# A change to a kernel

A Trainium2 kernel in raw Bass. Each change is traced through the code before it is run; then its result is given, and at the end why.

## The inputs

From the reference program:

~~~python
kernel_name = 'mk_adj_ffn_d1_adj_r2_2343b5'
~~~

The reference program's inputs, by name, type and shape:

~~~text
x: float32 [2048, 512]
adj: float32 [2048, 2048]
L0_gnn_W: float32 [8, 512, 64]
L0_gnn_a1: float32 [8, 64]
L0_gnn_a2: float32 [8, 64]
L0_gnn_W1: float32 [256, 512]
L0_gnn_b1: float32 [256]
L0_gnn_W2: float32 [128, 256]
L0_gnn_b2: float32 [128]
L0_gnn_W3: float32 [256, 128]
L0_gnn_b3: float32 [256]
L0_gnn_W4: float32 [512, 256]
L0_gnn_b4: float32 [512]
L0_ffn_gate_W: float32 [512, 8]
L0_ffn_gate_b: float32 [8]
L0_ffn_expert_W: float32 [8, 512, 512]
L0_ffn_expert_b: float32 [8, 512]
~~~

## The kernel

This version passes the check below. Parts that the changes do not touch are left out, as marked.

~~~python
from contextlib import ExitStack
import concourse.bass as bass
from concourse import mybir
ALU = mybir.AluOpType
ACT = mybir.ActivationFunctionType
AX = mybir.AxisListType
F32 = mybir.dt.float32
F32R = mybir.dt.float32r
BF16 = mybir.dt.bfloat16
RMAX = bass.bass_isa.ReduceOp.max
P = 128
N = 2048
F = 512
H = 8
D = 64
DX = D + 1
NT = N // P
KF = F // P
CH = 512
NC = N // CH
TC = CH // P
E = 8
# ... lines 23 to 25 left out
F1, F2, F3 = 256, 128, 256
ALPHA = 0.2
LN_EPS = 1e-5
# ... lines 29 to 40 stand in the diff
            return whole.enter_context(nc.semaphore(name))
        carried = sem("carried")
# ... lines 43 to 51 stand in the diff
        steep_d = sb(attention, "steep_d", [P, NT, H])
        s_rows3 = sb(attention, "s_rows3", [96, N], BF16)
        pick = sb(attention, "pick", [96, H + 1, P], BF16)
        adj_in = sb(attention, "adj_in", [P, 2, CH])
        rows = adj_bf[0:2 * H, 1].rearrange("p t i -> p (t i)").bitcast(F32)[:, 0:N]
        with ExitStack() as st:
            xs = sb(st, "xs", [P, NT, F])
            xt_hi = sb(st, "xt_hi", [P, 2, KF, CH], F32R)
            xt_lo = sb(st, "xt_lo", [P, 2, KF, CH], F32R)
# ... lines 61 to 87 left out
            with nc.Block() as block:
# ... lines 89 to 178 left out
                def _(pe):
                    pe.wait_ge(id_in, 16)
                    def turn(k):
                        for u in range(TC):
                            pe.wait_ge(xn_done, k * TC + u + 1)
                            for f in range(KF):
                                mm = pe.transpose(p_x[:, f, u * P:(u + 1) * P],
                                                  xn[:, u, f * P:(f + 1) * P], id_sb[:])
                                if u == TC - 1:
                                    mm.then_inc(xt_done, 1)
                    def products(k, b, first):
# ... lines 190 to 192 left out
                        for n, (l, r) in enumerate([(wa_hi, xt_hi), (wa_hi, xt_lo), (wa_lo, xt_hi)]):
                            for f in range(KF):
                                mm = pe.matmul(p_rows[:], l[:, f, :], r[:, b, f, :], start=(n + f == 0), stop=(n == 2 and f == KF - 1))
# ... lines 196 to 225 left out
            ones = sb(st, "ones", [P, P])
# ... lines 227 to 332 left out
        RB = 2
        HT = NG * TC
        with ExitStack() as st:
# ... lines 336 to 348 left out
            DXX = 2 * PARTS * DX
# ... lines 350 to 355 left out
            with nc.Block() as block:
# ... lines 357 to 391 left out
                def _(act):
                    act.sem_inc(relu_done, 2 * NG * JG)
                    def body(n, c, h, hb, cb):
                        act.wait_ge(s_ready, n + 1)
                        for g in range(NG):
                            act.wait_ge(m1_used, n * NG + g + 1)
                            act.wait_ge(m0_ready, n * NG + g + 1)
                            for j in range(JG):
                                t = g * JG + j
                                act.activation(m1[:, g, j, :], p_s[:, hb, :], ACT.Relu, scale=STEEP,
                                               bias=steep_d[:, t, bass.ds(h, 1)]).then_inc(relu_done, 1)
                    heads(act, body)
                @block.vector
                def _(dve):
# ... lines 406 to 413 left out
                    def body(n, c, h, hb, cb):
                        dve.wait_ge(conv_done, c * (NT // 2) + 1)
                        for g in range(NG):
                            edges = adj_bf[:, cb, g * JG:(g + 1) * JG, :]
                            dve.wait_ge(relu_done, (n * NG + g) * JG + (2 * NG + 1) * JG)
                            dve.tensor_tensor(m1[:, g], m1[:, g], edges, ALU.min).then_inc(m1_ready, 1)
                            dve.wait_ge(tiles_done, (n * NG + g) * TC + TC)
                            dve.wait_ge(m1_ready, n * NG + g + 1)
                            dve.tensor_tensor(m0[:, g % RB], edges, m1[:, g], ALU.subtract).then_inc(m0_ready, 1)
                            if g == 0:
                                evacuate(n, hb)
# ... lines 425 to 427 left out
                def _(pe):
# ... lines 429 to 434 left out
                    def body(n, c, h, hb, cb):
                        for g in range(NG):
                            if g == 1:
                                pe.wait_ge(relu_done, n * NG * JG + 2 * NG * JG)
                                pe.matmul(p_s[:, 1 - hb, :], pick[:, bass.ds(h + 1, 1), :].rearrange("p a c -> p (a c)"),
                                          s_rows3[:, bass.ds(c * CH, CH)], start=True, stop=True).then_inc(s_ready, 1)
                            pe.wait_ge(m1_ready, n * NG + g + 1)
                            for i in range(TC):
                                if g == 0:
                                    pe.wait_ge(acc_read, n * TC + i + 1)
                                for j in range(JG):
                                    mm = pe.matmul(p_acc[:, i, 0:DXX // 2], m1[:, g, j, i * P:(i + 1) * P],
                                                   uv[:, g * JG + j, bass.ds(h, 1), 0].rearrange("p a k d -> p (a k d)"),
                                                   start=(g == 0 and j == 0), stop=False, skip_group_check=True)
                            mm.then_inc(m1_used, 1)
                            pe.wait_ge(m0_ready, n * NG + g + 1 + NG)
                            for i in range(TC):
                                for j in range(JG):
                                    mm = pe.matmul(p_acc[:, i, DXX // 2:DXX], m0[:, g % RB, j, i * P:(i + 1) * P],
                                                   uv[:, g * JG + j, bass.ds(h, 1), 1].rearrange("p a k d -> p (a k d)"),
                                                   start=False, stop=(g == NG - 1 and j == JG - 1), skip_group_check=True)
                                mm.then_inc(tiles_done, 1)
                    heads(pe, body)
# ... lines 458 to 466 stand in the diff
            for name, src, k, m_ in layers:
                cut[name] = (sb(st, name + "_hi", [P, k // P, m_], F32R), sb(st, name + "_lo", [P, k // P, m_], F32R))
            b1_sb, b2_sb, b3_sb = sb(st, "b1_sb", [P, F1 // P]), sb(st, "b2_sb", [P, F2 // P]), sb(st, "b3_sb", [P, F3 // P])
            b4_sb = sb(st, "b4_sb", [P, F])
            h_sb = sb(st, "h_sb", [P, TC, F])
            e_sb = sb(st, "e_sb", [P, TC, F])
            et_hi = sb(st, "et_hi", [P, KF, CH], F32R)
            et_lo = sb(st, "et_lo", [P, KF, CH], F32R)
# ... lines 475 to 483 left out
            p_t = ps(st, "p_t", [P, KF, CH])
            p_m = ps(st, "p_m", [P, 4, CH])
# ... lines 486 to 491 left out
            xb_s, x2_s, stat_s, mean_s, var_s, rstd_s = (
                sem("xb_s"), sem("x2_s"), sem("stat_s"), sem("mean_s"), sem("var_s"), sem("rstd_s"))
            xn2_s, turned2, n_hi, n_lo, g_done, g_out = (
                sem("xn2_s"), sem("turned2"), sem("n_hi"), sem("n_lo"), sem("g_done"), sem("g_out"))
            raw, at = {}, 0
# ... lines 497 to 500 left out
            def spare(c):
                return num[:, c * TC:(c + 1) * TC].rearrange("p t h d -> p (t h d)")[:, 0:TC * F].rearrange("p (t f) -> p t f", f=F)
            def steps(stage_parts):
                for k in range(NC + 2):
                    for lag, part in stage_parts:
                        if 0 <= k - lag < NC:
                            part(k - lag)
            with nc.Block() as block:
                @block.sync
                def _(sp):
                    for i, (name, src, k, m_) in enumerate(layers):
                        sp.dma_start(raw[name], src.rearrange("(k p) m -> p k m", p=P)).then_inc(raw_in[i], 16)
# ... lines 513 to 521 stand in the diff
                    pool.memset(eps[:], LN_EPS).then_inc(half_s, 1)
                    pool.wait_ge(b_in, 64)
                    pool.wait_ge(half_s, 2)
                    def residual(c):
                        pool.wait_ge(xb_in[c], 16)
                        pool.tensor_tensor(spare(c), spare(c), b4_sb[:].unsqueeze(1).broadcast_to([P, TC, F]), ALU.add).then_inc(xb_s, 1)
                    def deviation(c):
                        pool.wait_ge(mean_s, TC * (c + 1))
                        pool.tensor_tensor(rstd[:], mv[:, :, 1], eps[:], ALU.add).then_inc(var_s, 1)
# ... lines 531 to 534 left out
                def _(dve):
                    for i, (name, src, k, m_) in enumerate(layers):
                        dve.wait_ge(raw_hi, i + 1)
                        dve.tensor_tensor(cut[name][1][:], raw[name], cut[name][0][:].bitcast(F32), ALU.subtract).then_inc(raw_lo, 1)
                    def heads_out(c):
# ... lines 540 to 544 left out
                        dve.tensor_tensor(h_sb[:].rearrange("p t (h d) -> p t h d", h=H), mine[:, :, :, 0:D],
                                          rden[:].unsqueeze(3).broadcast_to([P, TC, H, D]), ALU.mult).then_inc(h_step, 1)
                        dve.wait_ge(h_step, c * 5 + 2)
                        dve.tensor_scalar(e_sb[:], h_sb[:], 0.0, None, ALU.min).then_inc(h_step, 1)
                    def elu(c):
                        dve.wait_ge(exp_s, c + 1)
                        dve.scalar_tensor_tensor(h_sb[:], h_sb[:], 0.0, e_sb[:], ALU.max, ALU.add).then_inc(h_step, 1)
                        dve.wait_ge(h_step, c * 5 + 4)
                        dve.tensor_scalar(h_sb[:], h_sb[:], -1.0, None, ALU.add).then_inc(h_step, 1)
                    def enc_lo(c):
                        for f in range(KF):
                            dve.wait_ge(e_hi, c * KF + f + 1)
                            dve.tensor_tensor(et_lo[:, f, :], p_t[:, f, :], et_hi[:, f, :].bitcast(F32), ALU.subtract).then_inc(e_lo, 1)
                    def hidden_lo(c, first, slots):
                        for n, slot in enumerate(slots, first):
                            dve.wait_ge(y_act, c * 10 + 2 * n + 2)
                            dve.tensor_tensor(y_lo[:, slot, :], y_f[:, slot, :], y_hi[:, slot, :].bitcast(F32), ALU.subtract).then_inc(y_cut, 1)
                    def layer_out(c):
# ... lines 563 to 569 stand in the diff
                        for i in range(TC):
                            dve.wait_ge(stat_s, c * TC + i + 1)
                            dve.bn_aggr(mv[:, i, :], stats[:, i, :]).then_inc(mean_s, 1)
                    def norm(c):
                        dve.wait_ge(rstd_s, c + 1)
                        for i in range(TC):
                            dve.tensor_scalar(spare(c)[:, i, :], x2[:, c * TC + i, :], mv[:, i, 0:1], rstd[:, i:i + 1],
                                              ALU.subtract, ALU.mult).then_inc(xn2_s, 1)
# ... lines 578 to 586 stand in the diff
                def _(act):
                    for i, (name, src, k, m_) in enumerate(layers):
                        act.wait_ge(raw_in[i], 16)
                        act.activation(cut[name][0][:], raw[name], ACT.Copy).then_inc(raw_hi, 1)
# ... lines 591 to 594 left out
                    def enc_hi(c):
                        for f in range(KF):
                            act.wait_ge(turned, c * KF + f + 1)
                            act.activation(et_hi[:, f, :], p_t[:, f, :], ACT.Copy).then_inc(e_hi, 1)
                    hidden = [(0, b1_sb[:, 0:1], 0), (1, b1_sb[:, 1:2], 1), (2, b2_sb[:, 0:1], 0),
                              (0, b3_sb[:, 0:1], 0), (1, b3_sb[:, 1:2], 1)]
                    def relu(c, which):
                        for n in which:
                            bank, bias, slot = hidden[n]
                            act.wait_ge(mm_done, c * 9 + (5 if n == 3 else n + 1))
                            act.activation(y_f[:, slot, :], p_m[:, bank, :], ACT.Relu, bias=bias).then_inc(y_act, 1)
                            act.activation(y_hi[:, slot, :], p_m[:, bank, :], ACT.Relu, bias=bias).then_inc(y_act, 1)
# ... lines 607 to 619 stand in the diff
                    def product(dst, name, o, k, hi, lo):
                        w_h, w_l = cut[name]
                        for n, (l, r) in enumerate([(w_h, hi), (w_l, hi), (w_h, lo)]):
                            for f in range(k):
                                mm = pe.matmul(dst, l[:, f, o * P:(o + 1) * P], r[:, f, :], start=(n + f == 0), stop=(n == 2 and f == k - 1))
                        return mm
                    def turn(src, done):
                        for f in range(KF):
                            for i in range(TC):
                                mm = pe.transpose(p_t[:, f, i * P:(i + 1) * P], src[:, i, f * P:(f + 1) * P], id_sb[:])
                            mm.then_inc(done, 1)
                    def turn_enc(c):
                        pe.wait_ge(h_step, c * 5 + 5)
                        if c >= 2:
                            pe.wait_ge(n_lo, (c - 1) * KF)
                        turn(h_sb, turned)
# ... lines 636 to 646 stand in the diff
                        for o in range(F3 // P):
                            product(p_m[:, o, :], "w3", o, 1, y_hi, y_lo).then_inc(mm_done, 1)
                    def layer4(c):
                        pe.wait_ge(y_cut, c * 5 + 5)
                        if c:
                            pe.wait_ge(g_out, c)
                        w_h, w_l = cut["w4"]
# ... lines 654 to 660 stand in the diff
                        pe.wait_ge(xn2_s, (c + 1) * TC)
                        if c + 1 < NC:
                            pe.wait_ge(e_lo, (c + 2) * KF)
                        turn(spare(c), turned2)
                    def gate(c):
# ... lines 666 to 733 stand in the diff
                    def step(ins):
# ... lines 735 to 813 stand in the diff
    head_pick = np.zeros((96, H + 1, P), np.float32)
# ... lines 815 to 820 stand in the diff
        "w": np.asarray(L0_gnn_W).transpose(1, 0, 2).reshape(F, H * D),
        "a1": np.asarray(L0_gnn_a1).reshape(-1), "a2": np.asarray(L0_gnn_a2).reshape(-1),
        "w1": np.asarray(L0_gnn_W1).T, "b1": np.asarray(L0_gnn_b1).reshape(-1, P).T,
        "w2": np.asarray(L0_gnn_W2).T, "b2": np.asarray(L0_gnn_b2).reshape(-1, P).T,
        "w3": np.asarray(L0_gnn_W3).T, "b3": np.asarray(L0_gnn_b3).reshape(-1, P).T,
        "w4": np.asarray(L0_gnn_W4).T, "b4": np.asarray(L0_gnn_b4),
        "gate_w": np.asarray(L0_ffn_gate_W), "gate_b": np.asarray(L0_ffn_gate_b),
        "expert_w": np.asarray(L0_ffn_expert_W), "expert_b": np.asarray(L0_ffn_expert_b),
# ... lines 829 to 834 stand in the diff
    for name, a in arrays.items():
        a = np.ascontiguousarray(a)
        feeds["in_" + name] = a
        aps.append(nc.dram_tensor("in_" + name, a.shape, mybir.dt.from_np(a.dtype), kind="ExternalInput").ap())
# ... lines 839 to 842 left out
~~~

## The check

Each version is built for the chip and then run in the instruction-level simulator with its race detector on. The run must end, and the outputs must be finite and agree with the reference within bounds. A version can fail by a data race, a semaphore race, a deadlock, NaN or inf, wrong values, a read of memory that it has not written, or a refusal by the build. The simulator fills memory that was never written with NaN and refuses most reads of bytes that still belong to an earlier tile. The race detector takes semaphore waits and drains, with what follows from them, as order. Queue order serves between TensorE's matmuls and transposes, except in the row-tile case below; on another engine it does not order a compute instruction's write after an earlier compute instruction's read, whatever the distance. It also counts as data races, when nothing orders them, two engines on one PSUM bank and 32-partition quadrant, reads included; two matmuls from different row tiles of one tiling mode into one bank and quadrant; and two Pool instructions in which different Q7 cores both read or both write the same 16 partitions, the cores being counted from each operand's start partition. A wait on an engine's compute instruction covers its earlier compute instructions. Most reads of SBUF or PSUM bytes last written under another tensor's name are refused, padding included.

## Change 1, to the kernel above

~~~diff
--- before.py
+++ after.py
@@ -29,12 +29,14 @@
 GATE_EPS = 1e-4
 W_THRES = 0.1
 TOPK = 2
+NS = (TOPK * N + E * (P - 1)) // P
+XR = 3
 STEEP = float(2 ** 64)
 def layer_kernel(nc, x, adj_t, w, a1, a2, w1, b1, w2, b2, w3, b3, w4, b4,
-                 gate_w, gate_b, expert_w, expert_b, ident, head_pick, before, out):
+                 gate_w, gate_b, expert_w, expert_b, ident, head_pick, before, route, prefix, out):
     with ExitStack() as whole:
-        def sb(stack, name, shape, dt=F32):
-            return stack.enter_context(nc.sbuf_tensor(name, shape, dt))
+        def sb(stack, name, shape, dt=F32, side=None):
+            return stack.enter_context(nc.sbuf_tensor(name, shape, dt, side=side))
         def ps(stack, name, shape, dt=F32):
             return stack.enter_context(nc.psum_tensor(name, shape, dt))
         def sem(name):
@@ -43,9 +45,12 @@
         id_sb = sb(whole, "id_sb", [P, P])
         x_tiles = x.rearrange("(t p) f -> p t f", p=P)
         out_tiles = out.rearrange("(t p) f -> p t f", p=P)
+        xn2_d = nc.dram_tensor("xn2_d", (N, F), F32).ap()
+        y_d = nc.dram_tensor("y_d", (NS * P, F), F32).ap()
         adj_tiles = adj_t.rearrange("(t p) i -> p t i", p=P)
-        num = sb(whole, "num", [P, NT, H, DX])
-        colsum = sb(whole, "colsum", [P, H, DX])
+        sums_kept = ExitStack()
+        num = sb(sums_kept, "num", [P, NT, H, DX], side="right")
+        colsum = sb(sums_kept, "colsum", [P, H, DX], side="right")
         attention = ExitStack()
         scale = sb(attention, "scale", [P, NT, H, 2])
         adj_bf = sb(attention, "adj_bf", [P, 2, NT, CH], BF16)
@@ -458,9 +463,14 @@
         attention.close()
         late = ExitStack()
         x2 = sb(late, "x2", [P, NT, F])
-        x2t_hi = sb(late, "x2t_hi", [P, KF, N], F32R)
-        x2t_lo = sb(late, "x2t_lo", [P, KF, N], F32R)
-        sc = sb(late, "sc", [P, NT, E])
+        scores = sb(late, "scores", [P, NT, E])
+        route_sb = sb(late, "route_sb", [P, P + NS + 1 + NT + 1])
+        prefix_sb = sb(late, "prefix_sb", [P, 2, P], BF16)
+        gb_sb = sb(late, "gb_sb", [P, E])
+        tri = sb(late, "tri", [P, E * E])
+        raw_kept = ExitStack()
+        ew_raw = sb(raw_kept, "ew_raw", [P, E, KF, F])
+        ew_in, small_in, xn2_out = sem("ew_in"), sem("small_in"), sem("xn2_out")
         with ExitStack() as st:
             layers = [("w1", w1, F, F1), ("w2", w2, F1, F2), ("w3", w3, F2, F3), ("w4", w4, F3, F), ("gate", gate_w, F, E)]
             cut = {}
@@ -513,9 +523,18 @@
                     for dst, src in ((b1_sb, b1), (b2_sb, b2), (b3_sb, b3)):
                         sp.dma_start(dst[:], src).then_inc(b_in, 16)
                     sp.dma_start(b4_sb[:], b4.partition_broadcast(P)).then_inc(b_in, 16)
-                    for c in range(NC):
+                    for dst, src in ((gb_sb[:], gate_b.partition_broadcast(P)), (tri[:], before.partition_broadcast(P)),
+                                     (route_sb[:], route), (prefix_sb[:].rearrange("p a c -> p (a c)"), prefix)):
+                        sp.dma_start(dst, src).then_inc(small_in, 16)
+                    def load(c):
                         sp.wait_ge(h_step, c * 5 + 2)
                         sp.dma_start(spare(c), x_tiles[:, c * TC:(c + 1) * TC, :]).then_inc(xb_in[c], 16)
+                        for e in range(c * E // NC, (c + 1) * E // NC):
+                            sp.dma_start(ew_raw[:, e], expert_w[e].rearrange("(k p) f -> p k f", p=P)).then_inc(ew_in, 16)
+                    def store_norm(c):
+                        sp.wait_ge(xn2_s, (c + 1) * TC)
+                        sp.dma_start(xn2_d.rearrange("(t p) f -> p t f", p=P)[:, c * TC:(c + 1) * TC, :], spare(c)).then_inc(xn2_out, 16)
+                    steps([(0, load), (2, store_norm)])
                 @block.gpsimd
                 def _(pool):
                     pool.memset(half[:], -0.5).then_inc(half_s, 1)
@@ -563,7 +582,7 @@
                         dve.wait_ge(xb_s, c + 1)
                         for i in range(TC):
                             dve.wait_ge(mm_done, c * 9 + 6 + i)
-                            dve.tensor_tensor(x2[:, c * TC + i, :], p_m[:, (2 + i) % 4, :], spare(c)[:, i, :], ALU.add).then_inc(x2_s, 1)
+                            dve.tensor_tensor(x2[:, c * TC + i, :], p_m[:, i, :], spare(c)[:, i, :], ALU.add).then_inc(x2_s, 1)
                         for i in range(TC):
                             dve.wait_ge(x2_s, c * TC + i + 1)
                             dve.bn_stats(stats[:, i, :], x2[:, c * TC + i, :]).then_inc(stat_s, 1)
@@ -578,9 +597,8 @@
                     def norm_lo(c):
                         for f in range(KF):
                             dve.wait_ge(n_hi, c * KF + f + 1)
-                            here = (slice(None), f, slice(c * CH, (c + 1) * CH))
-                            dve.tensor_tensor(x2t_lo[here], p_t[:, f, :], x2t_hi[here].bitcast(F32), ALU.subtract).then_inc(n_lo, 1)
-                    steps([(2, norm), (0, heads_out), (1, lambda c: hidden_lo(c, 0, (0, 1))), (2, norm_lo),
+                            dve.tensor_tensor(et_lo[:, f, :], p_t[:, f, :], et_hi[:, f, :].bitcast(F32), ALU.subtract).then_inc(n_lo, 1)
+                    steps([(0, heads_out), (2, norm), (1, lambda c: hidden_lo(c, 0, (0, 1))), (2, norm_lo),
                            (1, lambda c: hidden_lo(c, 2, (0,))), (0, elu), (1, lambda c: hidden_lo(c, 3, (0, 1))),
                            (0, enc_lo), (1, layer_out)])
                 @block.scalar
@@ -607,13 +625,13 @@
                     def norm_hi(c):
                         for f in range(KF):
                             act.wait_ge(turned2, c * KF + f + 1)
-                            act.activation(x2t_hi[:, f, c * CH:(c + 1) * CH], p_t[:, f, :], ACT.Copy).then_inc(n_hi, 1)
-                    def scores(c):
+                            act.activation(et_hi[:, f, :], p_t[:, f, :], ACT.Copy).then_inc(n_hi, 1)
+                    def scores_out(c):
                         act.wait_ge(g_done, c + 1)
-                        act.activation(sc[:, c * TC:(c + 1) * TC, :], p_m[:, 3, 0:TC * E].rearrange("p (t e) -> p t e", e=E),
+                        act.activation(scores[:, c * TC:(c + 1) * TC, :], p_m[:, 3, 0:TC * E].rearrange("p (t e) -> p t e", e=E),
                                        ACT.Copy).then_inc(g_out, 1)
                     steps([(0, exp), (1, lambda c: relu(c, (0, 1))), (2, norm_hi), (1, lambda c: relu(c, (2,))),
-                           (2, scores), (1, lambda c: relu(c, (3, 4))), (0, enc_hi)])
+                           (2, scores_out), (1, lambda c: relu(c, (3, 4))), (0, enc_hi)])
                 @block.tensor
                 def _(pe):
                     pe.wait_ge(raw_lo, len(layers))
@@ -636,11 +654,13 @@
                     def layer1(c):
                         pe.wait_ge(e_lo, (c + 1) * KF)
                         if c:
-                            pe.wait_ge(x2_s, c * TC)
+                            pe.wait_ge(x2_s, c * TC - 2)
                         for o in range(F1 // P):
                             product(p_m[:, o, :], "w1", o, KF, et_hi, et_lo).then_inc(mm_done, 1)
                     def layer2(c):
                         pe.wait_ge(y_cut, c * 5 + 2)
+                        if c:
+                            pe.wait_ge(x2_s, c * TC)
                         product(p_m[:, 2, :], "w2", 0, 2, y_hi, y_lo).then_inc(mm_done, 1)
                     def layer3(c):
                         pe.wait_ge(y_cut, c * 5 + 3)
@@ -654,7 +674,7 @@
                         for i in range(TC):
                             for n, (l, r) in enumerate([(y_hi, w_h), (y_hi, w_l), (y_lo, w_h)]):
                                 for f in range(2):
-                                    mm = pe.matmul(p_m[:, (2 + i) % 4, :], l[:, f, i * P:(i + 1) * P], r[:, f, :],
+                                    mm = pe.matmul(p_m[:, i, :], l[:, f, i * P:(i + 1) * P], r[:, f, :],
                                                    start=(n + f == 0), stop=(n == 2 and f == 1))
                             mm.then_inc(mm_done, 1)
                     def turn_norm(c):
@@ -666,68 +686,125 @@
                         pe.wait_ge(n_lo, (c + 1) * KF)
                         w_h, w_l = cut["gate"]
                         for i in range(TC):
-                            at = slice((c * TC + i) * P, (c * TC + i + 1) * P)
-                            for n, (l, r) in enumerate([(x2t_hi, w_h), (x2t_hi, w_l), (x2t_lo, w_h)]):
+                            for n, (l, r) in enumerate([(et_hi, w_h), (et_hi, w_l), (et_lo, w_h)]):
                                 for f in range(KF):
-                                    mm = pe.matmul(p_m[:, 3, i * E:(i + 1) * E], l[:, f, at], r[:, f, :],
+                                    mm = pe.matmul(p_m[:, 3, i * E:(i + 1) * E], l[:, f, i * P:(i + 1) * P], r[:, f, :],
                                                    start=(n + f == 0), stop=(n == 2 and f == KF - 1))
                         mm.then_inc(g_done, 1)
                     steps([(1, layer1), (2, turn_norm), (1, layer2), (2, gate), (1, layer3), (0, turn_enc), (1, layer4)])
+        sums_kept.close()
+        raw_kept.close()
         with ExitStack() as st:
-            raw_w = sb(st, "raw_w", [P, 2, KF, F])
-            ew_hi = sb(st, "ew_hi", [P, 2, KF, F], F32R)
-            ew_lo = sb(st, "ew_lo", [P, 2, KF, F], F32R)
-            gb_sb = sb(st, "gb_sb", [P, E])
-            tri = sb(st, "tri", [P, E * E])
-            eb_sb = sb(st, "eb_sb", [E, F])
-            gt = sb(st, "gt", [P, NT, E, E])
-            eq = sb(st, "eq", [P, NT, E, E])
-            rank = sb(st, "rank", [P, NT, E])
+            ew_lo = sb(st, "ew_lo", [P, E, KF, F], F32R)
+            ew_hi = sb(st, "ew_hi", [P, E, KF, F], F32R)
+            xt_hi = sb(st, "xt_hi2", [P, XR, F], F32R)
+            xt_lo = sb(st, "xt_lo2", [P, XR, F], F32R)
+            ring = sb(st, "ring", [P, 2 * XR, F])
+            eb_bc = sb(st, "eb_bc", [P, E, F])
+            sel = sb(st, "sel", [P, NT, E])
+            sel_bf = sb(st, "sel_bf", [P, NT + 1, E], BF16)
+            pr = sb(st, "pr", [P, NT, E])
             col = sb(st, "col", [P, 4, NT])
-            pr = sb(st, "pr", [P, NT, E])
-            comb_t = num[:].rearrange("p t h d -> p (t h d)")[0:E, 0:N]
-            p_y = ps(st, "p_y", [P, 4, F])
-            p_c = ps(st, "p_c", [E, 3, CH])
-            ew_in = [sem("ew_in0"), sem("ew_in1")]
-            small_in, ewhi_s, ewlo_s, sc_step, ex2_s = (
-                sem("small_in"), sem("ewhi_s"), sem("ewlo_s"), sem("sc_step"), sem("ex2_s"))
-            ct_done, ct_out, y_done, y_read, out_s = sem("ct_done"), sem("ct_out"), sem("y_done"), sem("y_read"), sem("out_s")
-            RING = 4
+            ahead = sb(st, "ahead", [P, NT + 1, E])
+            pos_e = sb(st, "pos_e", [P, NT, E])
+            base = sb(st, "base", [P, 2, E])
+            pos = sb(st, "pos", [P, 2, NT])
+            tile_no = sb(st, "tile_no", [P, 2 * NT])
+            wts = sb(st, "wts", [P, 2, NT])
+            pos_u = sb(st, "pos_u", [P, 2, NT], mybir.dt.uint32)
+            ids = sb(st, "ids", [P, NS], mybir.dt.uint32)
+            slot_e = sb(st, "slot_e", [P, NS], mybir.dt.int32)
+            p_t = ps(st, "p_t2", [P, XR, F])
+            p_y = ps(st, "p_y", [P, XR, F])
+            p_r = ps(st, "p_r", [P, F])
+            xg, y_ring = ring[:, 0:XR, :], ring[:, XR:2 * XR, :]
+            work = ring[:].rearrange("p r f -> p (r f)")
+            EE = NT * E * E
+            gt = work[:, 0:EE].rearrange("p (t e f) -> p t e f", t=NT, e=E)
+            eq = work[:, EE:2 * EE].rearrange("p (t e f) -> p t e f", t=NT, e=E)
+            ge = work[:, 0:2 * NT * (NS + 1)].rearrange("p (t s) -> p t s", t=2 * NT)
+            cmp = work[:, 2 * NT * (NS + 1):][:, 0:NS * E]
+            cmp_n = cmp[:, 0:E * NT].rearrange("p (e k) -> p e k", e=E)
+            cmp_e = cmp[:, 0:E * E].rearrange("p (e f) -> p e f", e=E)
+            cmp_s = cmp.rearrange("p (s e) -> p s e", e=E)
+            QW = 2 * NT * NS
+            one_q = work[:, 2 * XR * F - QW:].bitcast(BF16).rearrange("p (t a s) -> p t a s", t=2 * NT, a=2)
+            one_r = eb_bc[:, E // 2:, :].rearrange("p e f -> p (e f)").bitcast(BF16).rearrange("p (t r) -> p t r", t=2 * NT)
+            own_q = eb_bc[:, 0:E // 2, :].rearrange("p e f -> p (e f)")[:, 0:QW].rearrange("p (t s) -> p t s", t=2 * NT)
+            back = eb_bc
+            iota_r = route_sb[:, 0:P]
+            bound = route_sb[:, P:P + NS + 1]
+            tile_t = route_sb[:, P + NS + 1:P + NS + 1 + NT]
+            own_p = route_sb[:, P + NS + 1 + NT:P + NS + 2 + NT]
+            eb_in, sc_step, ex2_s, ewhi_s, ewlo_s = sem("eb_in"), sem("sc_step"), sem("ex2_s"), sem("ewhi_s"), sem("ewlo_s")
+            prefix_done, node_done, q_scaled, ids_done = sem("prefix_done"), sem("node_done"), sem("q_scaled"), sem("ids_done")
+            xg_in = [sem(f"xg_in{r}") for r in range(XR)]
+            turned3, xthi_s, xtlo_s, y_done, y_s = sem("turned3"), sem("xthi_s"), sem("xtlo_s"), sem("y_done"), sem("y_s")
+            y_out = [sem(f"y_out{r}") for r in range(XR)]
+            GB = E
+            back_in = [sem(f"back_in{i}") for i in range(GB)]
+            mixed, out_s = sem("mixed"), sem("out_s")
+            AT_SEL, AT_PR, AT_Q, AT_R = 9, 11, 26, 29
+            DVE_CUTS = (2, 5, 7)
+            def slot_tiles(eng, body):
+                with eng.Fori(0, NS // XR - 1) as k:
+                    for r in range(XR):
+                        body(k * XR + r, k, r, False)
+                for r in range(XR):
+                    body(NS - XR + r, NS // XR - 1, r, r == XR - 1)
             with nc.Block() as block:
                 @block.sync
                 def _(sp):
-                    for dst, src in ((gb_sb[:], gate_b.partition_broadcast(P)), (tri[:], before.partition_broadcast(P)), (eb_sb[:], expert_b)):
-                        sp.dma_start(dst, src).then_inc(small_in, 16)
-                    ew = expert_w.rearrange("e (k p) f -> e p k f", p=P)
-                    with sp.Fori(0, E // 2) as ee:
-                        for b in range(2):
-                            sp.wait_ge(ewlo_s, ee * 2 + b + 1)
-                            sp.dma_start(raw_w[:, b], ew[bass.ds(ee * 2 + b, 1)].rearrange("e p k f -> p (e k) f")).then_inc(ew_in[b], 16)
+                    sp.wait_ge(node_done, 1)
+                    for e in range(E):
+                        sp.dma_start(eb_bc[:, e, :], expert_b[e].partition_broadcast(P)).then_inc(eb_in, 16)
+                    def body(s, k, r, last):
+                        sp.wait_ge(y_s, s + 1 + XR)
+                        sp.dma_start(y_d.rearrange("(s p) f -> s p f", p=P)[bass.ds(s, 1)].rearrange("a p f -> p (a f)"),
+                                     y_ring[:, r, :]).then_inc(y_out[r], 16)
+                    slot_tiles(sp, body)
                     for t in range(NT):
-                        sp.wait_ge(y_read, RING + (E) * NT + t + 1)
+                        sp.wait_ge(mixed, 2 * t + 2)
                         sp.dma_start(out_tiles[:, t, :], x2[:, t, :]).then_inc(out_s, 16)
                     sp.wait_ge(out_s, 16 * NT)
                 @block.gpsimd
                 def _(pool):
-                    pool.sem_inc(ewlo_s, 2)
-                    with pool.Fori(0, E // 2) as ee:
-                        for b in range(2):
-                            pool.wait_ge(ewhi_s, ee * 2 + b + 1)
-                            pool.tensor_tensor(ew_lo[:, b], raw_w[:, b], ew_hi[:, b].bitcast(F32), ALU.subtract).then_inc(ewlo_s, 1)
+                    for e in range(E):
+                        if e not in DVE_CUTS:
+                            pool.wait_ge(ewhi_s, e + 1)
+                            pool.tensor_tensor(ew_lo[:, e], ew_raw[:, e], ew_hi[:, e].bitcast(F32), ALU.subtract).then_inc(ewlo_s, 1)
+                    pool.wait_ge(xn2_out, 16 * NC)
+                    pool.wait_ge(ids_done, 1)
+                    for s in range(NS):
+                        if s >= XR:
+                            pool.wait_ge(turned3, s - XR + 1)
+                        pool.indirect_dma_start(xg[:, s % XR, :], None, xn2_d,
+                                                bass.IndirectOffsetOnAxis(ap=ids[:, s:s + 1], axis=0)).then_inc(xg_in[s % XR], 16)
+                    for r in range(XR):
+                        pool.wait_ge(y_out[r], 16 * (NS // XR + 1))
+                    for i in range(2 * NT):
+                        if i >= GB:
+                            pool.wait_ge(mixed, i - GB + 1)
+                        pool.indirect_dma_start(back[:, i % GB, :], None, y_d,
+                                                bass.IndirectOffsetOnAxis(ap=pos_u[:, i % 2, i // 2:i // 2 + 1], axis=0)).then_inc(back_in[i % GB], 16)
                 @block.scalar
                 def _(act):
-                    def cut_hi(ee, b):
-                        act.wait_ge(ew_in[b], 16 * (ee + 1))
-                        act.wait_ge(y_done, ee * 2 * NT + b * NT + 2 * NT)
-                        act.activation(ew_hi[:, b], raw_w[:, b], ACT.Copy).then_inc(ewhi_s, 1)
-                    act.sem_inc(y_done, 3 * NT)
-                    for b in range(2):
-                        cut_hi(0, b)
-                    act.wait_ge(sc_step, 7)
+                    act.wait_ge(ew_in, 16 * E)
+                    def cut_hi(e):
+                        act.activation(ew_hi[:, e], ew_raw[:, e], ACT.Copy).then_inc(ewhi_s, 1)
+                    for e in range(3):
+                        cut_hi(e)
+                    act.wait_ge(sc_step, AT_PR)
                     act.activation(pr[:], pr[:], ACT.Exp).then_inc(ex2_s, 1)
-                    with act.Fori(1, E // 2) as ee:
-                        for b in range(2):
-                            cut_hi(ee, b)
+                    for e in range(3, E):
+                        cut_hi(e)
+                    act.wait_ge(small_in, 64)
+                    act.wait_ge(sc_step, AT_Q)
+                    act.activation(one_q[:, :, 0, :], own_q, ACT.Copy, scale=own_p).then_inc(q_scaled, 1)
+                    def body(s, k, r, last):
+                        act.wait_ge(turned3, s + 1)
+                        act.activation(xt_hi[:, r, :], p_t[:, r, :], ACT.Copy).then_inc(xthi_s, 1)
+                    slot_tiles(act, body)
                 @block.vector
                 def _(dve):
                     steps = [0]
@@ -735,79 +812,146 @@
                         steps[0] += 1
                         ins.then_inc(sc_step, 1)
                         dve.wait_ge(sc_step, steps[0])
-                    dve.wait_ge(small_in, 48)
-                    step(dve.tensor_tensor(sc[:], sc[:], gb_sb[:].unsqueeze(1).broadcast_to([P, NT, E]), ALU.add))
-                    step(dve.tensor_scalar(sc[:], sc[:], GATE_EPS, None, ALU.max))
-                    other = sc[:].unsqueeze(2).broadcast_to([P, NT, E, E])
-                    own = sc[:].unsqueeze(3).broadcast_to([P, NT, E, E])
-                    step(dve.tensor_tensor(gt[:], other, own, ALU.is_gt))
-                    step(dve.tensor_tensor(eq[:], other, own, ALU.is_equal))
-                    ones_before = tri[:].rearrange("p (e f) -> p e f", e=E).unsqueeze(1).broadcast_to([P, NT, E, E])
-                    step(dve.tensor_tensor(eq[:], eq[:], ones_before, ALU.mult))
-                    step(dve.tensor_reduce(col[:, 0, :], sc[:], AX.X, ALU.max))
-                    step(dve.tensor_tensor(pr[:], sc[:], col[:, 0, :].unsqueeze(2).broadcast_to([P, NT, E]), ALU.subtract))
-                    step(dve.tensor_tensor(gt[:], gt[:], eq[:], ALU.add))
-                    step(dve.tensor_reduce(rank[:], gt[:], AX.X, ALU.add))
-                    step(dve.tensor_scalar(rank[:], rank[:], float(TOPK), None, ALU.is_lt))
+                    def cut_lo(e):
+                        dve.wait_ge(ewhi_s, e + 1)
+                        dve.tensor_tensor(ew_lo[:, e], ew_raw[:, e], ew_hi[:, e].bitcast(F32), ALU.subtract).then_inc(ewlo_s, 1)
+                    for r in range(XR):
+                        dve.sem_inc(y_out[r], 16)
+                    dve.sem_inc(y_s, XR)
+                    dve.wait_ge(small_in, 64)
+                    step(dve.tensor_tensor(scores[:], scores[:], gb_sb[:].unsqueeze(1).broadcast_to([P, NT, E]), ALU.add))
+                    step(dve.tensor_scalar(scores[:], scores[:], GATE_EPS, None, ALU.max))
+                    other = scores[:].unsqueeze(2).broadcast_to([P, NT, E, E])
+                    own = scores[:].unsqueeze(3).broadcast_to([P, NT, E, E])
+                    dve.wait_ge(xn2_out, 16 * NC)
+                    step(dve.tensor_tensor(eq, other, own, ALU.is_equal))
+                    tri_e = tri[:].rearrange("p (e f) -> p e f", e=E)
+                    step(dve.tensor_tensor(eq, eq, tri_e.unsqueeze(1).broadcast_to([P, NT, E, E]), ALU.mult))
+                    step(dve.tensor_tensor(gt, other, own, ALU.is_gt))
+                    step(dve.tensor_tensor(gt, gt, eq, ALU.add))
+                    step(dve.tensor_reduce(sel[:], gt, AX.X, ALU.add))
+                    step(dve.tensor_scalar(sel[:], sel[:], float(TOPK), None, ALU.is_lt))
+                    dve.memset(sel_bf[:, NT, :], 0.0)
+                    step(dve.tensor_copy(sel_bf[:, 0:NT, :], sel[:]))
+                    assert steps[0] == AT_SEL
+                    step(dve.tensor_reduce(col[:, 0, :], scores[:], AX.X, ALU.max))
+                    step(dve.tensor_tensor(pr[:], scores[:], col[:, 0, :].unsqueeze(2).broadcast_to([P, NT, E]), ALU.subtract))
+                    assert steps[0] == AT_PR
+                    dve.wait_ge(prefix_done, 1)
+                    step(dve.tensor_copy(ahead[:], p_r[:, 0:(NT + 1) * E].rearrange("p (t e) -> p t e", e=E)))
+                    step(dve.tensor_tensor(cmp_n, ahead[:, NT, :].unsqueeze(2).broadcast_to([P, E, NT]),
+                                           bound[:, 0:NT].unsqueeze(1).broadcast_to([P, E, NT]), ALU.is_gt))
+                    step(dve.tensor_reduce(base[:, 0, :], cmp_n, AX.X, ALU.add))
+                    step(dve.tensor_tensor(cmp_e, tri_e, base[:, 0:1, :].broadcast_to([P, E, E]), ALU.mult))
+                    step(dve.tensor_reduce(base[:, 0, :], cmp_e, AX.X, ALU.add))
+                    step(dve.tensor_scalar(base[:, 1, :], base[:, 0, :], float(P), None, ALU.mult))
+                    step(dve.tensor_tensor(pos_e[:], ahead[:, 0:NT, :], base[:, 1:2, :].broadcast_to([P, NT, E]), ALU.add))
+                    step(dve.tensor_tensor(pos_e[:], pos_e[:], sel[:], ALU.mult))
+                    step(dve.tensor_reduce(pos[:, 1, :], pos_e[:], AX.X, ALU.max))
+                    step(dve.tensor_reduce(pos[:, 0, :], pos_e[:], AX.X, ALU.add))
+                    step(dve.tensor_tensor(pos[:, 0, :], pos[:, 0, :], pos[:, 1, :], ALU.subtract))
+                    by_node = pos[:].rearrange("p a t -> p (a t)")
+                    step(dve.tensor_tensor(ge, by_node.unsqueeze(2).broadcast_to([P, 2 * NT, NS + 1]),
+                                           bound.unsqueeze(1).broadcast_to([P, 2 * NT, NS + 1]), ALU.is_ge))
+                    step(dve.tensor_reduce(tile_no[:], ge, AX.X, ALU.add))
+                    step(dve.scalar_tensor_tensor(tile_no[:], tile_no[:], -float(P), by_node, ALU.mult, ALU.add))
+                    step(dve.tensor_tensor(own_q, ge[:, :, 0:NS], ge[:, :, 1:NS + 1], ALU.subtract))
+                    assert steps[0] == AT_Q
+                    for a in range(2):
+                        at = slice(a * NT, (a + 1) * NT)
+                        step(dve.tensor_tensor(one_q[:, at, 1, :], own_q[:, at, :], tile_t.unsqueeze(2).broadcast_to([P, NT, NS]), ALU.mult))
+                    step(dve.tensor_tensor(one_r, iota_r.unsqueeze(1).broadcast_to([P, 2 * NT, P]),
+                                           tile_no[:].unsqueeze(2).broadcast_to([P, 2 * NT, P]), ALU.is_equal))
+                    assert steps[0] == AT_R
+                    step(dve.tensor_tensor(cmp_s, base[:, 1:2, :].broadcast_to([P, NS, E]), bound[:, 0:NS].unsqueeze(2).broadcast_to([P, NS, E]), ALU.is_le))
+                    begun = col[:].rearrange("p a t -> p (a t)")[:, 0:NS]
+                    step(dve.tensor_reduce(begun, cmp_s, AX.X, ALU.add))
+                    step(dve.tensor_scalar(slot_e[:], begun, -1.0, None, ALU.add))
+                    dve.wait_ge(node_done, 1)
+                    step(dve.tensor_copy(ahead[:].rearrange("p t e -> p (t e)")[:, 0:2 * NS], p_r[:, 256:256 + 2 * NS]))
+                    by_slot = ahead[:].rearrange("p t e -> p (t e)")[:, 0:2 * NS].rearrange("p (a s) -> p a s", a=2)
+                    dve.scalar_tensor_tensor(ids[:], by_slot[:, 1, :], float(P), by_slot[:, 0, :], ALU.mult, ALU.add).then_inc(ids_done, 1)
+                    for e in DVE_CUTS:
+                        cut_lo(e)
                     dve.wait_ge(ex2_s, 1)
                     step(dve.tensor_reduce(col[:, 1, :], pr[:], AX.X, ALU.add))
                     step(dve.reciprocal(col[:, 1, :], col[:, 1, :]))
                     step(dve.tensor_tensor(pr[:], pr[:], col[:, 1, :].unsqueeze(2).broadcast_to([P, NT, E]), ALU.mult))
-                    step(dve.scalar_tensor_tensor(pr[:], pr[:], W_THRES, rank[:], ALU.max, ALU.mult))
+                    step(dve.scalar_tensor_tensor(pr[:], pr[:], W_THRES, sel[:], ALU.max, ALU.mult))
                     step(dve.tensor_reduce(col[:, 2, :], pr[:], AX.X, ALU.add))
                     step(dve.tensor_scalar(col[:, 2, :], col[:, 2, :], float(TOPK), None, ALU.mult))
                     step(dve.reciprocal(col[:, 3, :], col[:, 2, :]))
                     step(dve.tensor_tensor(pr[:], pr[:], col[:, 3, :].unsqueeze(2).broadcast_to([P, NT, E]), ALU.mult))
-                    def expert(e, first):
-                        for t in range(NT):
-                            dve.wait_ge(y_done, e * NT + t + 1 + 3 * NT)
-                            if not first:
-                                dve.wait_ge(y_read, (e - 1) * NT + t + 1 + RING)
-                            dve.scalar_tensor_tensor(x2[:, t, :], p_y[:, t % RING, :], pr[:, t, bass.ds(e, 1)], x2[:, t, :],
-                                                     ALU.mult, ALU.add).then_inc(y_read, 1)
-                    dve.sem_inc(y_read, RING)
-                    expert(0, True)
-                    for t4 in range(NC):
-                        dve.wait_ge(ct_done, t4 + 1)
-                        dve.tensor_copy(comb_t[:, t4 * CH:(t4 + 1) * CH], p_c[:, t4 % 3, :]).then_inc(ct_out, 1)
-                    with dve.Fori(1, E) as e:
-                        expert(e, False)
+                    step(dve.tensor_tensor(pos_e[:], pos_e[:], pos[:, 1, :].unsqueeze(2).broadcast_to([P, NT, E]), ALU.is_equal))
+                    step(dve.tensor_tensor(pos_e[:], pr[:], pos_e[:], ALU.mult))
+                    step(dve.tensor_tensor(pr[:], pr[:], pos_e[:], ALU.subtract))
+                    step(dve.tensor_reduce(wts[:, 1, :], pos_e[:], AX.X, ALU.add))
+                    step(dve.tensor_reduce(wts[:, 0, :], pr[:], AX.X, ALU.add))
+                    step(dve.tensor_copy(pos_u[:], pos[:]))
+                    dve.wait_ge(eb_in, 16 * E)
+                    def lo(s, r):
+                        dve.wait_ge(xthi_s, s + 1)
+                        dve.tensor_tensor(xt_lo[:, r, :], p_t[:, r, :], xt_hi[:, r, :].bitcast(F32), ALU.subtract).then_inc(xtlo_s, 1)
+                    def body(s, k, r, last):
+                        if not last:
+                            lo(s + 1, (r + 1) % XR)
+                        dve.wait_ge(y_done, s + 1)
+                        dve.wait_ge(y_out[r], k * 16 + 16)
+                        e = dve.value_load(slot_e[0:1, bass.ds(s, 1)], min_val=0, max_val=E - 1)
+                        dve.tensor_tensor(y_ring[:, r, :], p_y[:, r, :], eb_bc[:, bass.ds(e, 1), :].rearrange("p a f -> p (a f)"),
+                                          ALU.add).then_inc(y_s, 1)
+                    lo(0, 0)
+                    slot_tiles(dve, body)
                     for t in range(NT):
-                        dve.wait_ge(y_done, E * NT + t + 1 + 3 * NT)
-                        dve.wait_ge(y_read, (E - 1) * NT + t + 1 + RING)
-                        dve.tensor_tensor(x2[:, t, :], p_y[:, t % RING, :], x2[:, t, :], ALU.add).then_inc(y_read, 1)
+                        for a in range(2):
+                            i = 2 * t + a
+                            dve.wait_ge(back_in[i % GB], 16 * (i // GB + 1))
+                            if a:
+                                dve.wait_ge(mixed, i)
+                            dve.scalar_tensor_tensor(x2[:, t, :], back[:, i % GB, :], wts[:, a, t:t + 1], x2[:, t, :],
+                                                     ALU.mult, ALU.add).then_inc(mixed, 1)
                 @block.tensor
                 def _(pe):
-                    def expert(e, b):
-                        pe.wait_ge(ewlo_s, e + 3)
-                        for t in range(NT):
-                            pe.wait_ge(y_read, e * NT + t + 1)
-                            for f in range(KF):
-                                hi, lo = x2t_hi[:, f, t * P:(t + 1) * P], x2t_lo[:, f, t * P:(t + 1) * P]
-                                pe.matmul(p_y[:, t % RING, :], hi, ew_hi[:, b, f, :], start=(f == 0), stop=False)
-                                pe.matmul(p_y[:, t % RING, :], hi, ew_lo[:, b, f, :], start=False, stop=False)
-                                mm = pe.matmul(p_y[:, t % RING, :], lo, ew_hi[:, b, f, :], start=False, stop=(f == KF - 1))
-                            mm.then_inc(y_done, 1)
-                    expert(0, 0)
-                    pe.wait_ge(sc_step, 18)
+                    pe.wait_ge(small_in, 64)
+                    pe.wait_ge(sc_step, AT_SEL)
+                    counts = p_r[:, 0:(NT + 1) * E].rearrange("p (t e) -> p t e", e=E)
+                    pe.matmul(counts, prefix_sb[:, 0, :], sel_bf[:], start=True, stop=False, skip_group_check=True)
                     for t in range(NT):
-                        if t == 3 * TC:
-                            pe.wait_ge(ct_out, 1)
-                        mm = pe.transpose(p_c[:, t // TC % 3, t % TC * P:(t % TC + 1) * P], pr[:, t, :], id_sb[:])
-                        if t % TC == TC - 1:
-                            mm.then_inc(ct_done, 1)
-                    expert(1, 1)
-                    with pe.Fori(1, E // 2) as ee:
-                        for b in range(2):
-                            expert(ee * 2 + b, b)
-                    pe.wait_ge(ct_out, NC)
-                    for t in range(NT):
-                        pe.wait_ge(y_read, E * NT + t + 1)
-                        pe.matmul(p_y[:, t % RING, :], comb_t[:, t * P:(t + 1) * P], eb_sb[:], start=True, stop=True).then_inc(y_done, 1)
+                        mm = pe.matmul(counts[:, t + 1:, :], prefix_sb[:, 1, :], sel_bf[:, t:t + 1, :].broadcast_to([P, NT - t, E]),
+                                       start=False, stop=(t == NT - 1), skip_group_check=True)
+                    mm.then_inc(prefix_done, 1)
+                    pe.wait_ge(q_scaled, 1)
+                    pe.wait_ge(sc_step, AT_R)
+                    for i in range(2 * NT):
+                        mm = pe.matmul(p_r[:, 256:256 + 2 * NS], one_r[:, i, :], one_q[:, i].rearrange("p a s -> p (a s)"),
+                                       start=(i == 0), stop=(i == 2 * NT - 1))
+                    mm.then_inc(node_done, 1)
+                    def turn(k, r):
+                        pe.wait_ge(xg_in[r], k * 16 + 16)
+                        for f in range(KF):
+                            mm = pe.transpose(p_t[:, r, f * P:(f + 1) * P], xg[:, r, f * P:(f + 1) * P], id_sb[:])
+                        mm.then_inc(turned3, 1)
+                    def body(s, k, r, last):
+                        if not last:
+                            turn(k + (r + 1) // XR, (r + 1) % XR)
+                        e = pe.value_load(slot_e[0:1, bass.ds(s, 1)], min_val=0, max_val=E - 1)
+                        pe.wait_ge(xtlo_s, s + 1)
+                        pe.wait_ge(y_s, s + 1)
+                        for f in range(KF):
+                            hi, lo = xt_hi[:, r, f * P:(f + 1) * P], xt_lo[:, r, f * P:(f + 1) * P]
+                            w_h, w_l = (w_[:, bass.ds(e, 1), f, :].rearrange("p a f -> p (a f)") for w_ in (ew_hi, ew_lo))
+                            pe.matmul(p_y[:, r, :], hi, w_h, start=(f == 0), stop=False)
+                            pe.matmul(p_y[:, r, :], hi, w_l, start=False, stop=False)
+                            mm = pe.matmul(p_y[:, r, :], lo, w_h, start=False, stop=(f == KF - 1))
+                        mm.then_inc(y_done, 1)
+                    turn(0, 0)
+                    pe.wait_ge(ewlo_s, E)
+                    slot_tiles(pe, body)
         late.close()
     return nc
 def kernel(x, adj, L0_gnn_W, L0_gnn_a1, L0_gnn_a2, L0_gnn_W1, L0_gnn_b1, L0_gnn_W2, L0_gnn_b2, L0_gnn_W3, L0_gnn_b3,
            L0_gnn_W4, L0_gnn_b4, L0_ffn_gate_W, L0_ffn_gate_b, L0_ffn_expert_W, L0_ffn_expert_b):
+    import ml_dtypes
     import numpy as np
     from concourse import bacc
     from concourse.bass_utils import run_bass_kernel_spmd
@@ -815,6 +959,10 @@
     for k in range(3):
         for h in range(H + 1):
             head_pick[32 * k + h, h] = 1.0
+    by_p = lambda row: np.broadcast_to(row.astype(np.float32), (P, row.size))
+    route = np.concatenate([by_p(np.arange(P) - P), by_p(P * np.arange(NS + 1)), by_p(np.arange(NT)),
+                            np.arange(P, dtype=np.float32)[:, None]], axis=1)
+    prefix = np.concatenate([np.triu(np.ones((P, P)), 1), np.ones((P, P))], axis=1).astype(ml_dtypes.bfloat16)
     arrays = {
         "x": np.asarray(x),
         "adj_t": np.asarray(adj).T,
@@ -829,6 +977,7 @@
         "ident": np.eye(P, dtype=np.float32),
         "head_pick": head_pick.reshape(96, (H + 1) * P),
         "before": np.tril(np.ones((E, E), np.float32), -1).reshape(-1),
+        "route": route, "prefix": prefix,
     }
     nc = bacc.Bacc("TRN2", target_bir_lowering=False, num_devices=1)
     feeds, aps = {}, []
~~~

### Trace

1. The hunks, in order.
   - Constants: NS = (4096+1016)//128 = 39, XR = 3.
   - `sb` gains `side`. `xn2_d` and `y_d` are DRAM. `num` and `colsum` move to the right side.
   - `x2t_*` and `sc` go. `scores`, `route_sb`, `prefix_sb`, `gb_sb`, `tri` and `ew_raw` come in.
   - Sync: small loads, `load`, `store_norm`.
   - `layer_out` and `layer4` use bank i. `norm_lo`, `norm_hi` and `gate` use `et_hi`/`et_lo`. DVE runs `heads_out` before `norm`.
   - PE: the `x2_s` waits are split.
   - The expert phase is replaced by routing, gathers, 39 slot tiles and a mix. The host adds `route` and `prefix`.

2. Space in the last phase. `id_sb` is 512. The late tensors are 32768+512+768+512+32+256 = 34848. `ew_lo`+`ew_hi` = 131072, `xt_*` = 12288, `ring` = 12288, `eb_bc` = 16384, and the small ones come to about 3520. The total is 210912 against about 208 KiB, so it fits by about 2 KB. PSUM takes 3+3+1 = 7 banks. The middle phase swaps 64 KiB of `x2t` for 64 KiB of `ew_raw`, so its growth is small.

3. Can the shared `et_hi` be overwritten early? At k=2 PE runs layer1(1), turn_norm(0), layer2(1), gate(0), layer3(1), turn_enc(2), layer4(1). `norm_hi(0)` waits `turned2`, which follows layer1(1)'s reads, and turn_norm(0) waited `e_lo` 8, which covers DVE's reads. `enc_hi(2)` waits `turned`, issued after gate(0), and gate(0) waited `n_lo` 4. At k=5 turn_norm(3) has no `e_lo` wait, but layer1(3) waited `e_lo` 16 and gate(2) waited `n_lo` 12. Both tensors are protected.

4. `p_m` banks. layer1(c) writes banks 0 and 1 after `x2_s` 4c-2, which is tiles 0 and 1 of chunk c-1. layer2 writes bank 2 after `x2_s` 4c. gate(c-1) writes bank 3 after that. At k=5 there is no layer2, but gate(3) waits `n_lo` 16, which DVE raises after layer_out(3). layer4(c) waits `g_out` c before bank 3, and `y_cut` 5c+5 covers the relu reads. layer_out waits `mm_done` 9c+6+i, and a chunk gives 2+1+2+4 = 9.

5. Is there a cycle after swapping `heads_out` and `norm`? `load(2)` wants `h_step` 12, given by heads_out(2) at k=2. `store_norm(0)` follows and wants `xn2_s` 4 from norm(0) in the same DVE step. Neither depends on the store, so none arises.

6. `ew_raw` is closed, yet Act, Pool and DVE read it. `ew_lo` is the first allocation of the new stack, with 65536 bytes at the same start. `tensor_tensor(ew_lo[:, e], ew_raw[:, e], ew_hi...)` is therefore elementwise in place. Act reads `ew_raw[:, e]` first, and `ewhi_s` e+1 gates the cut. The bytes read were last written under `ew_raw`. Pool takes five experts and DVE 2, 5 and 7, on disjoint slices, and PE waits for all 8. The alias holds.

7. Can new tensors over `num` collide with the `xn2_d` stores? `xt_lo2`, `ring`, `eb_bc` and the small tensors reach that space. DVE waits `xn2_out` 64 before `eq`, and before that it writes only `scores`, which is elsewhere. Act's `ew_hi` ends near 166432, below `colsum` at about 177,500. Pool waits the same semaphore. Closed.

8. Step counts. `sel_bf` is step 9, `pr` 11, `own_q` 26, `one_r` 29, which match the AT constants. Work words: `gt` 0-1024, `eq` 1024-2048, later `ge` 0-1280, `cmp` 1280-1592, `one_q` 1824-3072. `own_q` takes 1248 of 2048 words and `one_r` exactly 2048. `cmp_s`, written while PE reads `one_q`, stays below 1824. The unfinished `memset` of `sel_bf` is covered by the waited copy after it.

9. Routing values. The triu prefix gives the exclusive count inside a tile, and the ones block adds tile t to columns t+1 to 16, with 16-t blocks on both sides. Tile counts compare with 0,128,...,1920, and 2048 gives 16. `tile_no` = pos-128(tile+1) matches `iota_r` = r-128. Could a true position 0 be confused with an unselected expert? The two positions differ, so the maximum is above 0 and sum minus max returns the other, even when it is 0. `is_equal` against the maximum picks one expert. Padding slots get id 0, a valid row. `slot_e` counts bases at most 128s, minus one; empty experts share the next base, so the range is 0..7. Every value in bf16 is at most 128 in magnitude, and exact.

10. `p_r`. The second group's `start` clears the bank's bits at column 256, but PE waited step 29, after `ahead` was copied. DVE's second read waits `node_done`. `sync` overwrites `eb_bc` only after `node_done`, which follows `q_scaled` and step 29. No overlap.

11. Slot loop, s=0, 3 and 38. PE issues turn(s+1) before the product of s. Gather 3 waits `turned3` 1. `xt_hi` of slot 3 waits `turned3` 4, issued after product 1, hence after product 0's reads. PE's `y_s` s+1 at s=3 needs 4 = 3 primed + slot 0. At s=38 it needs 39, meaning slots 0 to 35. turn(3) reuses `p_t` bank 0 after `xtlo_s` 1 was waited. DVE waits `y_out[r]` 16k+16: 16 primed at k=0, 32 after the first store. The final sum is 16+13·16 = 224 = 16·14, as Pool waits.

12. Is priming a DMA semaphore a fault? The Trainium skill's DMA rules ask for a dedicated semaphore that is 0 at first DMA use. Here `dve.sem_inc(y_out[r], 16)` precedes. Order is clean, since the first store follows `y_s`, and one store per semaphore is in flight, so no wait can be met by the wrong increment. Whether a builder check enforces the zero is not shown; a risk remains.

13. Who orders `slot_e` for PE? `xg_in[0]` follows `ids_done`, which DVE raises after `slot_e`. `pos_u` reaches Pool through the `y_out` chain. `back` over `eb_bc` is written after all stores, hence after all bias reads. Mixing: gather i waits `mixed` i-7; DVE's a=1 waits `mixed` 2t+1; the output store waits 2t+2. Each `back_in[i]` has one gather in flight.

14. Operands. Each DVE op has at most one PSUM input, Pool touches only SBUF and DRAM, PE writes PSUM, and gathers go from Pool as the skill requires.

15. No certain fault is found. The riskiest access is the in-place cut of `ew_raw` into `ew_lo`, closed by `pool.wait_ge(ewhi_s, e + 1)` and its DVE twin. Remaining risks are the tight space and the primed `y_out`. The forecast is a pass.

Verdict before the run: it passes the check (chance of passing: 77 in 100).

### Result

The version passed the check.

## Why change 1 passed

A near version failed with a data race:

~~~text
RaceCondition: Single-core race (core 0)
WRITE(sel) without proper synchronization with prior op READ(num) that updates xn2_out to 64, but this WRITE only waited on xn2_out >= 16. The prior op is SDMA packets on HWDGE queue of SP (qSPDynamicHW) engines 0,1,2,3,4,5,6,7,8,9,10,11,12,13,14,15 (#72 on engine 0).
Prior Instruction I-3994 :  SP DMACopy wait:S[xn2_s]>=16 out=[dt.float32@xn2_d_set+786432:[[512, 128], [65536, 4], [1, 512]]] in=[dt.float32@num_set+6240:[[8320, 128], [512, 4], [1, 512]]] queue=qSPDynamicHW mode=Copy oob_is_err=True cce_op=AluOpType.bypass single_packet=False ant_dge_precooked=True  update:S[xn2_out]+=16
[cut]
~~~

From that version to this one (the hunks that bear on the fault; 4 others are left out):

~~~diff
--- before.py
+++ after.py
@@ -824,4 +824,5 @@
                     other = scores[:].unsqueeze(2).broadcast_to([P, NT, E, E])
                     own = scores[:].unsqueeze(3).broadcast_to([P, NT, E, E])
+                    dve.wait_ge(xn2_out, 16 * NC)
                     step(dve.tensor_tensor(eq, other, own, ALU.is_equal))
                     tri_e = tri[:].rearrange("p (e f) -> p e f", e=E)
~~~

The change puts `num` on the right side, and `sums_kept.close()` frees it before the expert phase. SP's `store_norm` is still reading it through `spare(c)`. Added up from the printed shapes, `sel` starts at byte 207392. If the right side ends at about 208 KiB, chunk 3's slice of `num` covers about 204,500 to 212,700, so `sel` lies inside it.

The near version's message names exactly this pair: WRITE(sel) against the READ(num) of I-3994, the store at `num_set+6240` (12·520 elements, chunk 3) that brings `xn2_out` to 64. The write was ordered only to 16. The diff adds `dve.wait_ge(xn2_out, 16 * NC)` before `eq`, the first DVE write into the reused area. `sel` comes later on DVE. Before the wait DVE writes only `scores`, which lies elsewhere. Pool has its own wait for 64 before the gathers.

The message gives the deciding rule: reused bytes, unless a later DMA packet of the same ring writes them, need a wait from which the completion of SP's earlier DMA read follows, here `xn2_out` at its full count of 64. The Trainium skill's DMA page agrees that only a completion semaphore tells that a transfer is done. How the near version came to be ordered at 16 is not shown by the printed lines.

The trace in hindsight. The forecast was right. Step 7 decided it: it asked whether tensors over `num` collide with the stores and quoted the wait for 64, whose absence the near version's message punishes. One detail of step 7 is off: by the same sums `xt_lo2` ends at 178720, inside `colsum` and below `num` at about 179,600, so it does not reach the bytes that the stores read. Its conclusion stands. Recounted: 210912 bytes in step 2, 1824 for `one_q` in step 8, and 224 in step 11 all hold. Step 15 names the in-place cut of `ew_raw` as the riskiest access; the near version's failure was at the `num` reuse instead. The result settles, for build and simulator, the tight space of step 2 and the primed `y_out` of step 12; a chip run of either is not run.

To carry over. When a change frees a buffer that a DMA store issued from SP still reads and places new tensors over it, find each engine's first write into those bytes and, unless it is a later DMA packet in the store's own ring, check that its waits, direct or through another engine, prove the store complete, as the store semaphore's full count does, 64 here and not 16.
